# Ordering of TensorE writes against Vector and Scalar reads in the shared PSUM banks of the per-round softmax and slot pipeline

A Trainium2 kernel in raw Bass, reviewed for correctness before it was run.

## The reference

~~~python
import numpy as np
import jax
import jax.numpy as jnp
def _softmax(x, axis=-1):
    return jax.nn.softmax(x, axis=axis)
def _gelu(x):
    return jax.nn.gelu(x, approximate=True)
def _silu(x):
    return jax.nn.silu(x)
def _sigmoid(x):
    return jax.nn.sigmoid(x)
def _layernorm(x, axis=-1, eps=1e-05):
    m = jnp.mean(x, axis=axis, keepdims=True)
    v = jnp.var(x, axis=axis, keepdims=True)
    return (x - m) / jnp.sqrt(v + eps)
def _scatter_add(tgt, idx, src, axis=0):
    return tgt.at[idx].add(src)
def _segment_sum(src, seg, n):
    return jax.ops.segment_sum(src, seg, n)
kernel_name = 'mk_gnn_resnorm_d1_gnn_r8_cb563f'
def setup_inputs(seed: int=0):
    np.random.seed(seed)
    _w = jnp.asarray
    def _rec_inputs():
        import jax
        import jax.numpy as jnp
        _gk = jax.random.key(seed)
        x = -0.0008691 + 1 * jax.random.normal(jax.random.fold_in(_gk, 1), (12500, 128), jnp.float32)
        _s = jax.random.randint(jax.random.fold_in(_gk, 2), (100000,), 0, 12500, jnp.int32)
        _d = jax.random.randint(jax.random.fold_in(_gk, 3), (100000,), 0, 12500, jnp.int32)
        _loop = jnp.arange(12500, dtype=jnp.int32)
        src = jnp.concatenate([_s, _d, _loop])
        dst = jnp.concatenate([_d, _s, _loop])
        _o = jnp.argsort(dst, stable=True)
        src = src[_o]
        dst = dst[_o]
        return (x, src, dst)
    x, src, dst = _rec_inputs()
    def _L0_gnn_setup():
        import jax, jax.numpy as jnp
        import numpy as np
        N_NODES = 1250
        N_EDGES = 80000
        D_IN = 128
        D_OUT = 128
        key = jax.random.key(seed)
        ks = jax.random.split(key, 8)
        x = jax.random.normal(ks[0], (N_NODES, D_IN), dtype=jnp.float32)
        edge_index = jax.random.randint(ks[1], (2, N_EDGES), 0, N_NODES, dtype=jnp.int64)
        batch = jnp.zeros((N_NODES,), dtype=jnp.int64)
        s_in = 1.0 / np.sqrt(D_IN)
        s_out = 1.0 / np.sqrt(D_OUT)
        W_lin = jax.random.uniform(ks[2], (D_OUT, D_IN), jnp.float32, -s_in, s_in)
        b_lin = jax.random.uniform(ks[3], (D_OUT,), jnp.float32, -s_in, s_in)
        W_gate = jax.random.uniform(ks[4], (1, D_IN), jnp.float32, -s_in, s_in)
        b_gate = jax.random.uniform(ks[5], (1,), jnp.float32, -s_in, s_in)
        W_out = jax.random.uniform(ks[6], (D_OUT, D_OUT), jnp.float32, -s_out, s_out)
        b_out = jax.random.uniform(ks[7], (D_OUT,), jnp.float32, -s_out, s_out)
        return {'x': x, 'edge_index': edge_index, 'batch': batch, 'W_lin': W_lin, 'b_lin': b_lin, 'W_gate': W_gate, 'b_gate': b_gate, 'W_out': W_out, 'b_out': b_out}
    _L0_gnn_all = _L0_gnn_setup()
    _L0_gnn_in = {k: v for k, v in _L0_gnn_all.items() if k in ('W_lin', 'b_lin', 'W_gate', 'b_gate', 'W_out', 'b_out')}
    del _L0_gnn_all
    return {'x': x, 'src': src, 'dst': dst, 'L0_gnn_W_lin': _L0_gnn_in['W_lin'], 'L0_gnn_b_lin': _L0_gnn_in['b_lin'], 'L0_gnn_W_gate': _L0_gnn_in['W_gate'], 'L0_gnn_b_gate': _L0_gnn_in['b_gate'], 'L0_gnn_W_out': _L0_gnn_in['W_out'], 'L0_gnn_b_out': _L0_gnn_in['b_out']}
def reference(x, src, dst, L0_gnn_W_lin, L0_gnn_b_lin, L0_gnn_W_gate, L0_gnn_b_gate, L0_gnn_W_out, L0_gnn_b_out):
    import jax
    import jax.numpy as jnp
    def _L0_gnn_ref(x, edge_index, batch, W_lin, b_lin, W_gate, b_gate, W_out, b_out):
        import jax, jax.numpy as jnp
        import numpy as np
        N_NODES = 1250
        N_EDGES = 80000
        D_IN = 128
        D_OUT = 128
        row, col = (edge_index[0], edge_index[1])
        n = x.shape[0]
        messages = x[col]
        gate = messages @ W_gate.T + b_gate
        h = messages @ W_lin.T + b_lin
        g = gate[:, 0]
        seg_max = jax.ops.segment_max(g, row, num_segments=n)
        e = jnp.exp(g - seg_max[row])
        denom = jax.ops.segment_sum(e, row, num_segments=n) + 1e-16
        attn = (e / denom[row])[:, None]
        pooled = jax.ops.segment_sum(attn * h, row, num_segments=n)
        return pooled @ W_out.T + b_out
    edge_index = jnp.stack([src, dst])
    batch0 = jnp.zeros((12500,), jnp.int32)
    x = _layernorm(x + _L0_gnn_ref(x, edge_index, batch0, L0_gnn_W_lin, L0_gnn_b_lin, L0_gnn_W_gate, L0_gnn_b_gate, L0_gnn_W_out, L0_gnn_b_out), axis=-1)
    return x
_drawn_inputs = setup_inputs
def setup_inputs(seed=0):
    import zlib
    import numpy as np
    out = dict(_drawn_inputs(seed))
    spreads = {}
    factors = {}
    for name, (base, spread) in spreads.items():
        noise = np.random.default_rng([zlib.crc32(name.encode()), seed]).standard_normal(out[name].shape)
        drawn = base * np.exp(spread * noise) if base else spread * noise
        out[name] = jnp.asarray(drawn.astype(out[name].dtype))
    for name, factor in factors.items():
        out[name] = (out[name] * factor).astype(out[name].dtype)
    return out
~~~

## The kernel before

This version failed with a data race:

~~~text
PsumBankConflict: PSUM bank conflict (core 0): PE WRITE(bank5) and the earlier DVE READ(bank5) both use PSUM bank 5, partitions 0-31, and nothing orders them: the earlier instruction is DVE instruction #802 and engine PE is only synchronized with DVE instructions through #801. Two engines may not access one 2048-byte PSUM bank within the same 32-partition quadrant at the same time, reads included and whether or not their bytes overlap (here partitions 0-127 on DVE and 0-127 on PE): the bank is one single-ported RAM per partition and the hardware does not arbitrate. On trn2 the NEFF runs to completion and NRT reports TRAINIUM_NC_ERROR_TYPE_PSUM_COLLISION (NRT_EXEC_COMPLETED_WITH_ERR, code 1004), a colliding read can return corrupted data and a colliding Activation or DVE write is mostly dropped; measured for every pairing of a PE write, an Activation read or write and a DVE read or write in one block, clean across quadrants and across banks. Order the two with a semaphore wait, or put them on different banks. (neuron-cc's scheduler fences such pairs, in a pass concourse does not run; Tile serializes the accesses to each PSUM bank.)
[cut]
~~~

Parts that the change does not touch are left out, as marked.

~~~python
import numpy as np
import concourse.bass as bass
from concourse import mybir
from contextlib import ExitStack
F32 = mybir.dt.float32
BF16 = mybir.dt.bfloat16
I32 = mybir.dt.int32
ALU = mybir.AluOpType
ACT = mybir.ActivationFunctionType
AX = mybir.AxisListType
ENGINE = mybir.EngineType
P = 128
NODES, FEAT, EDGES = 12500, 128, 212500
BLOCKS = -(-NODES // P)
LAST_ROWS = NODES - (BLOCKS - 1) * P
DST_BITS, ROW_BITS, PLACE_BITS = 14, 14, 7
KEY_BASE = 0x40000000
DST_MASK, ROW_MASK, PLACE_MASK, BLOCK_MASK = (1 << DST_BITS) - 1, (1 << ROW_BITS) - 1, P - 1, 127
LAST_KEY = KEY_BASE | (BLOCKS * P - 1) << DST_BITS
LOG_COLS, LOG_ROWS = 8, 7
BIG = 7
LOG_BIG = LOG_COLS + LOG_ROWS
LOG_KEYS = LOG_BIG + 3
BCOLS = 1 << LOG_COLS
COLS = BIG * BCOLS
KEYS = P * COLS
HALF = COLS // 2
BANK = 512
PARTS = [(0, 4), (4, 7)]
LAG = 2
MAIN_COLS = 1656
REST_ROWS, REST_COLS = 14, 38
KEY_COLS = MAIN_COLS + REST_COLS
TAIL_ROWS = 16
T = 40
TILES = -(-EDGES // P)
CHUNKS = -(-TILES // T)
SLOTS = TILES + BLOCKS - 1
ROUNDS = -(-SLOTS // T)
RING = 5
WINDOW = 4
BATCH = 4
NB = T // BATCH
WIDTH = FEAT + 1
ROW = FEAT + 2
NODE_ROWS, NODE_COLS = 125, 100
TURN = 3
X_PARTS = 4
BATCHES = [(at, min(TURN, NODE_COLS - at)) for at in range(0, NODE_COLS, TURN)]
NEG = -1.0e30
FAR = 1.0e6
GB = 7
GROUPS = BLOCKS // GB
Z = 4
def check_shapes():
    assert P * MAIN_COLS + REST_ROWS * REST_COLS == EDGES and NODE_ROWS * NODE_COLS == NODES and EDGES < KEYS and EDGES % P
    assert CHUNKS * T * P < KEYS and (WINDOW - 1) * T >= BLOCKS - 1 and NODES < BLOCKS * P
    assert RING == WINDOW + 1 and SLOTS - 1 <= TILES - 1 + BLOCKS - 1
    assert KEY_COLS <= COLS and PARTS[1][0] * BCOLS <= MAIN_COLS and HALF == GB * FEAT and GB == 7
# ... lines 60 to 73 left out
def graph_attention(nc, x, src, dst, w_lin, b_lin, w_gate, b_gate, w_out, b_out, out):
    check_shapes()
    with ExitStack() as ctx:
        def sb(name, shape, dt=F32):
            return ctx.enter_context(nc.sbuf_tensor(name, shape, dt))
        def sem(name):
            return ctx.enter_context(nc.semaphore(name))
        table = nc.dram_tensor("node_table", (NODES, ROW), F32).ap()
        skeys = nc.dram_tensor("sorted_keys", (1 + KEYS + TAIL_ROWS * P,), I32).ap()
# ... lines 83 to 151 left out
        in_ring = T * ROW // (GB * FEAT)
        x_ring = [(c, k) for c in (CHUNKS - 5, CHUNKS - 4) for k in range(in_ring)]
        x_sort = [group_in(buf, k * HALF) for buf in (rows_a, rows_b) for k in range(2)]
        x_at = x_sort + [group_in(ring, c % RING * T * ROW + k * GB * FEAT) for c, k in x_ring]
# ... lines 156 to 163 left out
        bank = [ctx.enter_context(nc.psum_tensor(f"bank{k}", [P, 512], F32)) for k in range(8)]
# ... lines 165 to 180 left out
        sums_blank = sem("sums_blank")
        ends_ready, ended_summed, slots_placed = sem("ends_ready"), sem("ended_summed"), sem("slots_placed")
        rows_chosen, places_ready, drops_chosen, drops_ready = sem("rows_chosen"), sem("places_ready"), sem("drops_chosen"), sem("drops_ready")
        k3_loaded = [sem(f"k3_loaded{k}") for k in range(2)]
        k3_used = sem("k3_used")
        prep_done, prep_turned, prep_copied = sem("prep_done"), sem("prep_turned"), sem("prep_copied")
        rows_gathered = [sem(f"rows_gathered{k}") for k in range(RING)]
        gates_turned, run_max_done, tile_max_turned, carry_done, carry_turned = (
            sem("gates_turned"), sem("run_max_done"), sem("tile_max_turned"), sem("carry_done"), sem("carry_turned"))
        expo_done, expo_turned, weights_ready, rows_weighed = sem("expo_done"), sem("expo_turned"), sem("weights_ready"), sem("rows_weighed")
        spread_done, tiles_summed, sums_added = sem("spread_done"), sem("tiles_summed"), sem("sums_added")
        x_in, x_biased = [sem(f"x_in{k}") for k in range(3)], sem("x_biased")
# ... lines 193 to 212 left out
        def loop(engine, start, end):
            return nc.Fori(start, end, engines=[engine], hint_back_edge=True)
        block = ctx.enter_context(nc.Block())
        def group_of(a, g, parts):
# ... lines 217 to 222 left out
        def _(sp):
# ... lines 224 to 259 left out
            for g in range(len(x_sort)):
                load_x(g)
            for c in range(1, CHUNKS):
                sp.wait_ge(k3_used, c)
                load_chunk(c)
# ... lines 265 to 276 left out
        def _(pool):
# ... lines 278 to 282 left out
            pool.memset(sums, 0.0).then_inc(sums_blank, 1)
            for c in range(CHUNKS):
                pool.wait_ge(prep_copied, c + 1)
                if c >= RING:
# ... lines 287 to 307 left out
        def _(act):
# ... lines 309 to 316 left out
            act.wait_ge(wc_ready, 1)
            act.activation(wcg[:, 0:FEAT], bank[5][:, 0:P], ACT.Copy).then_inc(wc_copied, 1)
            for c in range(TURN):
                act.activation(row_bias[:, c, 0:FEAT], bank[5][0:1, P:2 * P], ACT.Copy)
            act.wait_ge(weights_loaded, 16 * 6)
            act.activation(row_bias[:, :, FEAT], bg[:, 0:1].to_broadcast([1, TURN]), ACT.Copy)
            act.drain().then_inc(wc_copied, 1)
            def copy_nodes(b):
                at, n = BATCHES[b]
                act.wait_ge(nodes_turned, b + 1)
                if b >= 2:
                    act.wait_ge(nodes_mixed, b - 1)
                act.activation(nodes_t[b % 2][:, 0:n * NODE_ROWS], bank[b % 2][:, 0:n * NODE_ROWS], ACT.Copy).then_inc(nodes_copied, 1)
            def keep_rows(b):
                at, n = BATCHES[b]
                act.wait_ge(nodes_mixed, b + 1)
                act.activation(node_rows[:, at:at + n, 1:ROW],
                               bank[2 + b % 2][0:NODE_ROWS, 0:n * WIDTH].rearrange("p (n f) -> p n f", f=WIDTH), ACT.Copy).then_inc(rows_kept, 1)
            copy_nodes(0)
            for b in range(len(BATCHES)):
                if b + 1 < len(BATCHES):
                    copy_nodes(b + 1)
                keep_rows(b)
            for k, back, g, _ in turning:
                into = rows_a if back else turn_a
                for ps, at, n, filled in banks_of(k, back, g):
                    act.wait_ge(turned[g], filled)
                    act.activation(into[:, at:at + n], ps[:, 0:n], ACT.Copy).then_inc(turn_copied[g], 1)
            def copy_prep(c):
                act.wait_ge(prep_turned, c + 1)
                act.activation(gather_at[c % 2][:, :], prep_ps, ACT.Copy)
                act.activation(tile_pen[c % 2][:, :], tile_pen_ps, ACT.Copy)
                act.drain().then_inc(prep_copied, 1)
            def keep_drops(n):
                act.wait_ge(drops_chosen, n + 1)
                if n >= 2:
                    act.wait_ge(sums_added, slots_upto(n - 1) + 2 * BATCH)
                act.activation(drops[n % 2][:, :], drop_ps, ACT.Exp).then_inc(drops_ready, 1)
            def weigh(c):
                act.wait_ge(expo_turned, c + 1)
                act.activation(weights[c % 2][:, :], expo_ps, ACT.Exp).then_inc(weights_ready, 1)
                keep_drops(c)
                act.wait_ge(weights_ready, c + 1)
                for t in range(-(-tiles_of(c) // BATCH) * BATCH):
                    row = chunk_rows[c % RING][:, t, 0:WIDTH]
                    last = act.activation(row, row, ACT.Copy, scale=weights[c % 2][:, t:t + 1])
                    if t % BATCH == BATCH - 1:
                        last.then_inc(rows_weighed, 1)
            copy_prep(0)
            for c in range(CHUNKS):
                if c + 1 < CHUNKS:
                    copy_prep(c + 1)
                weigh(c)
            for n in range(CHUNKS, ROUNDS):
                keep_drops(n)
            act.activation(warm[:, :], eps_col[:, :], ACT.Sqrt)
            def take_root(g):
                act.wait_ge(var_ready, g + 1)
                act.activation(std[g % 2][:, :], mean_var[g % 2][:, :, 1], ACT.Sqrt, bias=eps_col[:, 0:1]).then_inc(std_ready, 1)
            def normalise(g):
                act.wait_ge(norm_ready, g + 1)
                for c in range(GB):
                    act.activation(x_at[g][:, c, :], mixed[g % Z][:, c, :], ACT.Identity,
                                   scale=inv_std[g % 2][:, c:c + 1], bias=shift[g % 2][:, c:c + 1])
                act.drain().then_inc(out_ready, 1)
            take_root(0)
            for g in range(GROUPS):
                if g + 1 < GROUPS:
                    take_root(g + 1)
                normalise(g)
        @block.tensor
        def _(pe):
            pe.wait_ge(weights_loaded, 16 * 6)
            pe.wait_ge(consts_ready, 1)
            pe.nop(nofuse=True)
            pe.transpose(bank[4][:, 0:P], wo_sb[:, :], ident[:, :]).then_inc(wo_turned, 1)
            pe.wait_ge(wo_copied, 1)
            pe.matmul(bank[5][:, 0:P], lhsT=wl_sb[:, :], rhs=wo_t[:, :], start=True, stop=True)
            pe.matmul(bank[5][0:1, P:2 * P], lhsT=bl_col[:, :], rhs=wo_t[:, :], start=True, stop=True).then_inc(wc_ready, 1)
            def turn_nodes(b):
                at, n = BATCHES[b]
                if b >= 2:
                    pe.wait_ge(nodes_copied, b - 1)
                for q in range(X_PARTS):
                    if at <= q * NODE_COLS // X_PARTS < at + n:
                        pe.wait_ge(x_loaded[q], 16)
                for c in range(n):
                    last = pe.transpose(bank[b % 2][:, c * NODE_ROWS:(c + 1) * NODE_ROWS], node_x[:, at + c, :],
                                        ident[0:NODE_ROWS, 0:NODE_ROWS])
                last.then_inc(nodes_turned, 1)
            def mix_nodes(b):
                at, n = BATCHES[b]
                pe.wait_ge(nodes_copied, b + 1)
                if b >= 2:
                    pe.wait_ge(rows_kept, b - 1)
                pe.matmul(bank[2 + b % 2][0:NODE_ROWS, 0:n * WIDTH], lhsT=ones[0:1, 0:NODE_ROWS],
                          rhs=row_bias[:, 0:n, :].rearrange("p n f -> p (n f)"), start=True, stop=False)
                for c in range(n):
                    last = pe.matmul(bank[2 + b % 2][0:NODE_ROWS, c * WIDTH:(c + 1) * WIDTH],
                                     lhsT=nodes_t[b % 2][:, c * NODE_ROWS:(c + 1) * NODE_ROWS], rhs=wcg[:, :], start=False, stop=c == n - 1)
                last.then_inc(nodes_mixed, 1)
            pe.wait_ge(wc_copied, 1)
            turn_nodes(0)
            for b in range(len(BATCHES)):
                if b + 1 < len(BATCHES):
                    turn_nodes(b + 1)
                mix_nodes(b)
            pe.wait_ge(rows_kept, len(BATCHES))
            for k, back, g, steps in turning:
                if back:
                    from_ = (turn_a, turn_b)[min(k - LOG_COLS, LOG_ROWS) % 2]
                else:
                    from_ = (rows_a, rows_b)[max(0, k - LOG_BIG) % 2]
                pe.wait_ge(steps_done[g], steps)
                for ps, at, n, _ in banks_of(k, back, g):
                    for q in range(0, n, P):
                        last = pe.transpose(ps[:, q:q + P], from_[:, at + q:at + q + P], ident[:, :])
                    last.then_inc(turned[g], 1)
            def turn_prep(n):
                if n < CHUNKS:
                    pe.wait_ge(prep_done, n + 1)
                    if n > 0:
                        pe.wait_ge(prep_copied, n)
                    pe.nop(nofuse=True)
                    pe.transpose(prep_ps, dst_f[:, :], ident[0:T, 0:T])
                    pe.transpose(tile_pen_ps, pen_tile[n % 2][:, P - 1:P], ident[0:T, 0:T]).then_inc(prep_turned, 1)
                pe.wait_ge(ends_ready, n + 1)
                if n > 0:
                    pe.wait_ge(places_ready, n)
                pe.nop(nofuse=True)
                for k in range(WINDOW):
                    last = pe.matmul(ended_ps, lhsT=ones[0:T, :], rhs=ended[:, k, :], start=k == 0, stop=k == WINDOW - 1)
                last.then_inc(ended_summed, 1)
            def turn_softmax(c):
                pe.wait_ge(rows_gathered[c % RING], 16 * sum(tiles_of(d) for d in range(c % RING, c + 1, RING)))
                pe.nop(nofuse=True)
                pe.transpose(gate_rows, chunk_rows[c % RING][:, :, ROW - 1], ident[:, :]).then_inc(gates_turned, 1)
                pe.wait_ge(run_max_done, c + 1)
                pe.nop(nofuse=True)
                pe.transpose(tile_max_ps, run_max[:, P - 1:P], ident[0:T, 0:T]).then_inc(tile_max_turned, 1)
                pe.wait_ge(carry_done, c + 1)
                pe.nop(nofuse=True)
                pe.transpose(carry_ps, carry[0:1, 0:T], ident[0:1, 0:1]).then_inc(carry_turned, 1)
                pe.wait_ge(expo_done, c + 1)
                pe.nop(nofuse=True)
                pe.transpose(expo_ps, expo[:, :], ident[0:T, 0:T]).then_inc(expo_turned, 1)
            def choose_rows(n):
                pe.wait_ge(slots_placed, n + 1)
                pe.nop(nofuse=True)
                for k in range(WINDOW):
                    last = pe.matmul(rows_ps, lhsT=row_f[k][:, :], rhs=chosen[n % 2][:, k, :], start=k == 0, stop=k == WINDOW - 1)
                last.then_inc(rows_chosen, 1)
            def choose_drops(n):
                if n > 0:
                    pe.wait_ge(drops_ready, n)
                for k in range(WINDOW):
                    last = pe.matmul(drop_ps, lhsT=drop_x[k][:, :], rhs=chosen[n % 2][:, k, :], start=k == 0, stop=k == WINDOW - 1)
                last.then_inc(drops_chosen, 1)
            def weighed_for(n, b):
                whole = sum(-(-tiles_of(c) // BATCH) for c in range(min(n, CHUNKS)))
                return whole + (min(b + 1, -(-tiles_of(n) // BATCH)) if n < CHUNKS else 0)
            def sum_slots(n):
                for b in range(batches_of(n)):
                    pe.wait_ge(spread_done, batches_upto(n) + b + 1)
                    pe.wait_ge(rows_weighed, weighed_for(n, b))
                    pe.wait_ge(sums_added, slots_upto(n) + (b + 1) * BATCH)
                    if b % 2 == 0:
                        pe.nop(nofuse=True)
                        many = min(2, batches_of(n) - b) * BATCH
                        got = nc.values_load_multi_w_load_instructions(
                            pe_at[n % 2][0:1, b * BATCH:b * BATCH + many], engines=[mybir.EngineType.PE], min_val=0,
                            max_val=(RING * T - 1) * ROW, skip_runtime_bounds_check_because="a tile's place in the ring")[1]
                    for u in range(BATCH):
                        slot = (b % 2) * BATCH + u
                        last = pe.matmul(tile_ps(slot), lhsT=spread[:, slot, :], rhs=ring[:, bass.ds(got[slot], WIDTH)],
                                         start=True, stop=True)
                    last.then_inc(tiles_summed, 1)
            turn_prep(0)
            choose_rows(0)
            for n in range(ROUNDS):
                if n + 1 < ROUNDS:
                    turn_prep(n + 1)
                if n < CHUNKS:
                    turn_softmax(n)
                choose_drops(n)
                if n + 1 < ROUNDS:
                    choose_rows(n + 1)
                sum_slots(n)
        @block.vector
        def _(dve):
            dve.memset(zero_key[:, :], 0).then_inc(zero_ready, 1)
            dve.memset(rows_a[:, :], as_float(LAST_KEY))
            dve.memset(ones[:, :], 1.0)
            dve.memset(eps_col[:, :], 1e-5)
            dve.memset(carry[:, :], NEG)
            dve.wait_ge(iotas_ready, 1)
            dve.tensor_copy(iota_row[:, :], iota_i[:, :])
            dve.tensor_copy(part_idx[:, :], part_idx_i[:, :])
            dve.memset(bit_i[:, 0:1], 1)
            dve.drain()
            dve.tensor_scalar(ident[:, :], iota_row[:, :], part_idx[:, 0:1], None, ALU.is_equal)
            dve.memset(ends[:, :], -FAR)
            for k in range(WINDOW):
                dve.memset(row_f[k][:, :], 0.0)
                dve.memset(drop_x[k][:, :], 0.0)
            for m in range(WINDOW):
                for k in range(WINDOW):
                    dve.tensor_scalar(window_at[:, m, k:k + 1], part_idx[0:T, :], float((k - m + WINDOW - 1) % WINDOW * T), None, ALU.add)
            dve.tensor_scalar(base_rows[:, :], iota_row[:, 0:T], float((WINDOW - 1) * T), float(P), ALU.add, ALU.mult)
            dve.tensor_scalar(base_cols[:, :], iota_row[0:1, 0:T], float((WINDOW - 1) * T), float(WIDTH), ALU.add, ALU.mult)
            for k in range(LOG_ROWS):
                dve.tensor_scalar(bit_i[:, k + 1:k + 2], part_idx_i[:, :], k, 1, ALU.logical_shift_right, ALU.bitwise_and)
            dve.drain()
            dve.tensor_scalar(signs[:, :], bit_i[:, :], 2.0, -1.0, ALU.mult, ALU.add)
            dve.drain().then_inc(consts_ready, 1)
            dve.tensor_tensor(flips[:, :], signs[:, 1:], signs[:, 0:LOG_ROWS], ALU.mult)
            keys_i = rows_a.ap().bitcast(I32)
            dve.wait_ge(src_loaded, 32)
            dve.wait_ge(dst_loaded, 32)
            for here in ((slice(0, P), slice(0, MAIN_COLS)), (slice(0, REST_ROWS), slice(MAIN_COLS, KEY_COLS))):
                dve.tensor_scalar(part_i[here], src_i[here], DST_BITS, KEY_BASE, ALU.logical_shift_left, ALU.bitwise_or)
                dve.drain()
                dve.tensor_tensor(keys_i[here], part_i[here], dst_i[here], ALU.bitwise_or)
            dve.drain()
            def prepare(c):
                k3c, par = k3[c % 2], c % 2
                dve.wait_ge(k3_loaded[par], 48 * (c // 2 + 1))
                own = k3c[:, 1, :]
                dve.tensor_scalar(node_i[:, :, :], k3c[:, :, :], DST_BITS, None, ALU.logical_shift_right)
                dve.tensor_scalar(dst_r[:, :], own, DST_MASK, None, ALU.bitwise_and)
                dve.tensor_scalar(row_r[:, :], own, DST_BITS, ROW_MASK, ALU.logical_shift_right, ALU.bitwise_and)
                dve.tensor_scalar(prev_place_i[:, :], k3c[:, 0, 0:1], DST_BITS, PLACE_MASK, ALU.logical_shift_right, ALU.bitwise_and)
                dve.tensor_scalar(block_i[:, :], k3c[:, 1, P - 1:P], DST_BITS + PLACE_BITS, BLOCK_MASK, ALU.logical_shift_right, ALU.bitwise_and)
                dve.drain().then_inc(k3_used, 1)
                if c > 0:
                    dve.wait_ge(prep_turned, c)
                    dve.wait_ge(rows_chosen, c)
                dve.tensor_copy(node_f[:, :, :], node_i[:, :, :])
                dve.tensor_copy(dst_f[:, :], dst_r[:, :])
                dve.tensor_copy(row_f[c % WINDOW][:, :], row_r[:, :])
                dve.tensor_copy(prev_place[par][:, :], prev_place_i[:, :])
                dve.tensor_copy(block_f[:, :], block_i[:, :])
                dve.drain()
                dve.tensor_scalar(pen_tile[par][:, :], node_f[:, 1, :], node_f[:, 0, 0:1], NEG, ALU.not_equal, ALU.mult)
                dve.tensor_tensor(pen[par][:, :, :], node_f[:, 1:2, :].to_broadcast([T, 2, P]), node_f[:, 0:3:2, :], ALU.not_equal)
                dve.tensor_scalar(ends[:, c % WINDOW:c % WINDOW + 1], block_f[:, :], part_idx[0:T, 0:1], float(c * T), ALU.add, ALU.add)
                dve.drain()
                dve.tensor_scalar(pen[par][:, :, :], pen[par][:, :, :], NEG, None, ALU.mult)
                dve.tensor_scalar(goes_on[par][:, :], pen_tile[par][:, 0:1], 0.0, None, ALU.is_equal)
                dve.drain().then_inc(prep_done, 1)
            def find_ended(n):
                if n >= CHUNKS:
                    dve.memset(ends[:, n % WINDOW:n % WINDOW + 1], FAR)
                    dve.drain()
                if n > 0:
                    dve.wait_ge(ended_summed, n)
                dve.scalar_tensor_tensor(ended[:, :, :], ends[:, :].unsqueeze(2).to_broadcast([T, WINDOW, T]), float(-n * T),
                                         iota_row[0:T, 0:T].unsqueeze(1).to_broadcast([T, WINDOW, T]), ALU.add, ALU.is_lt).then_inc(ends_ready, 1)
            def place_slots(n):
                first = (n - (WINDOW - 1)) % RING * T
                dve.wait_ge(ended_summed, n + 1)
                if n >= 2:
                    dve.wait_ge(drops_chosen, n - 1)
                at = ended_ps
                dve.tensor_tensor(chosen[n % 2][:, :, :], at[0:T, :].unsqueeze(1).to_broadcast([T, WINDOW, T]),
                                  window_at[:, n % WINDOW, :].unsqueeze(2).to_broadcast([T, WINDOW, T]), ALU.is_equal)
                dve.drain().then_inc(slots_placed, 1)
                dve.scalar_tensor_tensor(slot_rows[n % 2][:, :], at, float(-P), base_rows[:, :], ALU.mult, ALU.add)
                dve.scalar_tensor_tensor(dve_at[n % 2][:, :], at[0:1, :], float(-WIDTH), base_cols[:, :], ALU.mult, ALU.add)
                dve.tensor_scalar(place[:, :], at[0:1, :], float(first), None, ALU.add)
                dve.tensor_scalar(wraps[:, :], at[0:1, :], float(first), float(RING * T), ALU.add, ALU.is_ge)
                dve.drain()
                dve.scalar_tensor_tensor(slot_cols[:, :], wraps[:, :], float(-RING * T), place[:, :], ALU.mult, ALU.add)
                dve.drain()
                dve.tensor_scalar(pe_at[n % 2][:, :], slot_cols[:, :], float(ROW), None, ALU.mult)
            def find_places(n):
                dve.wait_ge(rows_chosen, n + 1)
                dve.tensor_tensor(places[n % 2][:, :], rows_ps, slot_rows[n % 2][:, :], ALU.subtract)
                dve.drain().then_inc(places_ready, 1)
            rows, turns = (rows_a, rows_b), (turn_a, turn_b)
            done = [0, 0]
            def after_last(g):
                if done[g]:
                    dve.wait_ge(steps_done[g], done[g])
            def step_ends(g, ins):
                ins.then_inc(steps_done[g], 1)
                done[g] += 1
            def exchange_mirrored(g, a, b, k):
                va, vb = (v[:, cols_of(g)].rearrange("p (a t j) -> p a t j", t=2, j=1 << (k - 1)) for v in (a, b))
                after_last(g)
                dve.tensor_tensor(vb[:, :, 0, :], va[:, :, 0, :], va[:, :, 1, ::-1], ALU.min)
                step_ends(g, dve.tensor_tensor(vb[:, :, 1, :], va[:, :, 0, ::-1], va[:, :, 1, :], ALU.max))
            def exchange(g, a, b, s):
                va, vb = (v[:, cols_of(g)].rearrange("p (a t j) -> p a t j", t=2, j=1 << s) for v in (a, b))
                after_last(g)
                dve.tensor_tensor(vb[:, :, 0, :], va[:, :, 0, :], va[:, :, 1, :], ALU.min)
                step_ends(g, dve.tensor_tensor(vb[:, :, 1, :], va[:, :, 0, :], va[:, :, 1, :], ALU.max))
            def exchange_big(g, a, b, s):
                va, vb = (v[:, :].rearrange("p (b c) -> p b c", c=BCOLS) for v in (a, b))
                after_last(g)
                blocks = range(*PARTS[g])
                for n in blocks:
                    mate = n + (1 << s)
                    if not n >> s & 1 and mate < BIG:
                        dve.tensor_tensor(vb[:, n, :], va[:, n, :], va[:, mate, :], ALU.min)
                        ins = dve.tensor_tensor(vb[:, mate, :], va[:, n, :], va[:, mate, :], ALU.max)
                    elif not n >> s & 1:
                        ins = dve.tensor_copy(vb[:, n, :], va[:, n, :])
                step_ends(g, ins)
            def sign_of(k, n):
                return 1 if k == LOG_KEYS or n >> (k - LOG_BIG) & 1 else -1
            def set_signs(g, k):
                after_last(g)
                if k < LOG_BIG:
                    c = k - LOG_COLS
                    ins = dve.tensor_scalar(rows_a[:, cols_of(g)], rows_a[:, cols_of(g)], flips[:, c:c + 1], None, ALU.mult)
                elif k == LOG_BIG:
                    for n in range(*PARTS[g]):
                        here = rows_a[:, n * BCOLS:(n + 1) * BCOLS]
                        ins = dve.tensor_scalar(here, here, signs[:, LOG_ROWS:], float(sign_of(k, n)), ALU.mult, ALU.mult)
                else:
                    for n in range(*PARTS[g]):
                        if sign_of(k, n) != sign_of(k - 1, n):
                            here = rows_a[:, n * BCOLS:(n + 1) * BCOLS]
                            ins = dve.tensor_scalar(here, here, -1.0, None, ALU.mult)
                step_ends(g, ins)
            def short_phases():
                n = 0
                for k in range(1, LOG_COLS):
                    for s in reversed(range(k)):
                        for g in range(2):
                            if s == k - 1:
                                exchange_mirrored(g, rows[n % 2], rows[1 - n % 2], k)
                            else:
                                exchange(g, rows[n % 2], rows[1 - n % 2], s)
                        n += 1
                assert n % 2 == 0
            def sort_step(g, k, kind, n):
                if kind == "signs":
                    set_signs(g, k)
                elif kind == "big":
                    exchange_big(g, rows[n % 2], rows[1 - n % 2], k - LOG_BIG - 1 - n)
                elif kind == "turned":
                    if n == 0:
                        dve.wait_ge(turn_copied[g], 4 * (k - LOG_COLS - 1) + 2)
                    exchange(g, turns[n % 2], turns[1 - n % 2], min(k - LOG_COLS, LOG_ROWS) - 1 - n)
                else:
                    if n == 0 and k > LOG_COLS:
                        dve.wait_ge(turn_copied[g], 4 * (k - LOG_COLS - 1) + 4)
                    if k == LOG_COLS and n == 0:
                        exchange_mirrored(g, rows[0], rows[1], k)
                    else:
                        exchange(g, rows[n % 2], rows[1 - n % 2], LOG_COLS - 1 - n)
            def by_turns(steps, lag):
                for n in range(len(steps) + lag):
                    if n < len(steps):
                        sort_step(0, *steps[n])
                    if n >= lag:
                        sort_step(1, *steps[n - lag])
            short_phases()
            def kinds(k, lengths):
                return [(k, kind, n) for kind, length in lengths for n in range(length)]
            def in_rows(k):
                return kinds(k, (("rows", LOG_COLS),)) + kinds(k + 1, (("signs", 1), ("big", max(0, k + 1 - LOG_BIG))))
            by_turns(kinds(LOG_COLS, (("signs", 1),)), LAG)
            for k in range(LOG_COLS, LOG_KEYS - 1):
                by_turns(in_rows(k), LAG)
                by_turns(kinds(k + 1, (("turned", min(k + 1 - LOG_COLS, LOG_ROWS)),)), LAG)
            by_turns(kinds(LOG_KEYS - 1, (("rows", LOG_COLS),)), LAG)
            set_signs(0, LOG_KEYS)
            for g in range(2):
                after_last(g)
            for n in range(BIG - 4):
                a0, a1, b0, b1 = (v[:, m * BCOLS:(m + 1) * BCOLS] for v in (rows_a, rows_b) for m in (n, n + 4))
                dve.tensor_tensor(b0, a0, a1, ALU.min)
                dve.tensor_tensor(b1, a0, a1, ALU.max)
            alone = slice((BIG - 4) * BCOLS, 4 * BCOLS)
            step_ends(0, dve.tensor_copy(rows_b[:, alone], rows_a[:, alone]))
            dve.drain().then_inc(steps_done[1], 2)
            done[1] += 2
            big = kinds(LOG_KEYS, (("big", LOG_KEYS - LOG_BIG),))[1:]
            by_turns(big, LAG)
            last_turned, last_rows = kinds(LOG_KEYS, (("turned", LOG_ROWS),)), kinds(LOG_KEYS, (("rows", LOG_COLS),))
            for g, steps in ((0, last_turned), (1, last_turned[:LAG + 1]), (0, last_rows), (1, last_turned[LAG + 1:] + last_rows[:1])):
                for step in steps:
                    sort_step(g, *step)
            prepare(0)
            find_ended(0)
            for step in last_rows[1:]:
                sort_step(1, *step)
            assert done == [all_steps, all_steps]
            dve.wait_ge(sums_blank, 1)
            dve.drain().then_inc(sums_added, 2 * BATCH)
            def softmax(c):
                par = c % 2
                dve.wait_ge(gates_turned, c + 1)
                dve.tensor_tensor_scan(run_max[:, :], pen[par][:, 0, :], gate_rows, NEG, ALU.add, ALU.max)
                dve.drain().then_inc(run_max_done, 1)
                dve.wait_ge(prep_copied, c + 1)
                dve.wait_ge(tile_max_turned, c + 1)
                dve.tensor_tensor_scan(carry[0:1, 1:T + 1], tile_pen[par][:, :], tile_max_ps, carry[0:1, 0:1], ALU.add, ALU.max)
                dve.drain().then_inc(carry_done, 1)
                dve.wait_ge(carry_turned, c + 1)
                dve.tensor_copy(carry_col[:, :], carry_ps)
                dve.tensor_copy(carry[0:1, 0:1], carry[0:1, T:T + 1])
                dve.drain()
                dve.scalar_tensor_tensor(run_max2[:, :], pen_tile[par][:, :], carry_col[:, 0:1], run_max[:, :], ALU.add, ALU.max)
                dve.drain()
                dve.tensor_tensor_scan(seg_max[:, ::-1], pen[par][:, 1, ::-1], run_max2[:, ::-1], NEG, ALU.add, ALU.max)
                dve.drain()
                dve.tensor_tensor(expo[:, :], gate_rows, seg_max[:, :], ALU.subtract)
                dve.scalar_tensor_tensor(drop[:, :], carry_col[:, :], seg_max[:, 0:1], goes_on[par][:, :], ALU.subtract, ALU.mult)
                dve.drain()
                if c >= 1:
                    dve.wait_ge(drops_chosen, c)
                dve.tensor_scalar(drop_x[c % WINDOW][:, :], iota_row[0:T, :], prev_place[par][:, 0:1], drop[:, 0:1], ALU.is_equal, ALU.mult)
                dve.drain().then_inc(expo_done, 1)
# ... lines 734 to 745 left out
            def add_slots(n, at, first_half):
                end = batches_of(n)
                for b in range(0, 2) if first_half else range(2, end + 2):
                    if b < end and b % 2 == 0:
                        dve.nop(nofuse=True)
                        at.update(slot_values(n, b))
                    if b >= 2:
# ... lines 753 to 764 left out
            for n in range(ROUNDS):
                if n + 1 < CHUNKS:
                    prepare(n + 1)
                if n + 1 < ROUNDS:
                    find_ended(n + 1)
                at = {}
                add_slots(n, at, True)
                if n < CHUNKS:
                    softmax(n)
                if n + 1 < ROUNDS:
                    place_slots(n + 1)
                if n < CHUNKS:
                    dve.wait_ge(weights_ready, n + 1)
                dve.wait_ge(drops_ready, n + 1)
                add_slots(n, at, False)
                if n + 1 < ROUNDS:
# ... lines 781 to 808 left out
_INS = ['x', 'src', 'dst', 'L0_gnn_W_lin', 'L0_gnn_b_lin', 'L0_gnn_W_gate', 'L0_gnn_b_gate', 'L0_gnn_W_out', 'L0_gnn_b_out']
def kernel(**inputs):
# ... lines 811 to 814 left out
    for name in _INS:
        a = np.ascontiguousarray(inputs[name])
        arrays[f"in_{name}"] = a
        args.append(nc.dram_tensor(f"in_{name}", a.shape, mybir.dt.from_np(a.dtype), kind="ExternalInput").ap())
    out = nc.dram_tensor("out_0", (NODES, FEAT), F32, kind="ExternalOutput").ap()
# ... lines 820 to 823 left out
~~~

## The change

The change makes sure that no engine is still reading a shared PSUM bank when TensorE next writes it. `slots_placed` is now raised after all the Vector reads of `ended_ps`, so `choose_rows` cannot start on that bank early. The `expo_ps` transpose waits for the previous round's read of `drop_ps`, and `choose_drops` waits until ScalarE has taken `expo_ps`. Nothing that is computed changes.

~~~diff
--- before.py
+++ after.py
@@ -458,18 +458,24 @@
                 pe.nop(nofuse=True)
                 pe.transpose(carry_ps, carry[0:1, 0:T], ident[0:1, 0:1]).then_inc(carry_turned, 1)
                 pe.wait_ge(expo_done, c + 1)
                 pe.nop(nofuse=True)
+                if c > 0:
+                    pe.wait_ge(drops_ready, c)
+                    pe.nop(nofuse=True)
                 pe.transpose(expo_ps, expo[:, :], ident[0:T, 0:T]).then_inc(expo_turned, 1)
             def choose_rows(n):
                 pe.wait_ge(slots_placed, n + 1)
                 pe.nop(nofuse=True)
                 for k in range(WINDOW):
                     last = pe.matmul(rows_ps, lhsT=row_f[k][:, :], rhs=chosen[n % 2][:, k, :], start=k == 0, stop=k == WINDOW - 1)
                 last.then_inc(rows_chosen, 1)
             def choose_drops(n):
+                if n < CHUNKS:
+                    pe.wait_ge(weights_ready, n + 1)
                 if n > 0:
                     pe.wait_ge(drops_ready, n)
+                pe.nop(nofuse=True)
                 for k in range(WINDOW):
                     last = pe.matmul(drop_ps, lhsT=drop_x[k][:, :], rhs=chosen[n % 2][:, k, :], start=k == 0, stop=k == WINDOW - 1)
                 last.then_inc(drops_chosen, 1)
             def weighed_for(n, b):
@@ -579,14 +585,13 @@
                     dve.wait_ge(drops_chosen, n - 1)
                 at = ended_ps
                 dve.tensor_tensor(chosen[n % 2][:, :, :], at[0:T, :].unsqueeze(1).to_broadcast([T, WINDOW, T]),
                                   window_at[:, n % WINDOW, :].unsqueeze(2).to_broadcast([T, WINDOW, T]), ALU.is_equal)
-                dve.drain().then_inc(slots_placed, 1)
                 dve.scalar_tensor_tensor(slot_rows[n % 2][:, :], at, float(-P), base_rows[:, :], ALU.mult, ALU.add)
                 dve.scalar_tensor_tensor(dve_at[n % 2][:, :], at[0:1, :], float(-WIDTH), base_cols[:, :], ALU.mult, ALU.add)
                 dve.tensor_scalar(place[:, :], at[0:1, :], float(first), None, ALU.add)
                 dve.tensor_scalar(wraps[:, :], at[0:1, :], float(first), float(RING * T), ALU.add, ALU.is_ge)
-                dve.drain()
+                dve.drain().then_inc(slots_placed, 1)
                 dve.scalar_tensor_tensor(slot_cols[:, :], wraps[:, :], float(-RING * T), place[:, :], ALU.mult, ALU.add)
                 dve.drain()
                 dve.tensor_scalar(pe_at[n % 2][:, :], slot_cols[:, :], float(ROW), None, ALU.mult)
             def find_places(n):
~~~

## The check

The check is the build for the chip, then a run in the instruction-level simulator with its race detector on. The run must end, and the outputs must be finite and agree with the reference within bounds. The ways it can end:

A. it passes
B. a data race: two accesses to the same memory (SBUF, PSUM or DRAM) that nothing orders, a PSUM bank conflict among them
C. a semaphore race: a wait that different increments can meet, or an increment or clear that is not ordered with a wait and can change what the wait sees
D. deadlock or hang: instructions wait on each other for ever, whether the build finds the cycle, the simulator stops, or the run times out
E. NaN or inf turns up in an output or on the way
F. wrong values: finite, but they differ from the reference by more than the check allows
G. a read of memory that was never written or still holds another tile's data, or an access out of bounds
H. the build refuses the kernel: no space, an operand or instruction that the hardware rules do not allow, or a check of the builder such as low-precision accumulation
I. the chip stops the program with an error

## The review, before the run

**The reported pair, bank 5.** DVE #801 is most likely the `chosen` instruction before the old drain carrying `slots_placed`, and #802 the `slot_rows` read of `at = ended_ps`. The PE write is then `rows_ps` in `choose_rows(0)`.

All five reads of `at` now precede `dve.drain().then_inc(slots_placed, 1)`: `chosen`, `slot_rows`, `dve_at`, `place` and `wraps`. Later instructions read only SBUF. The moved drain still separates `place`/`wraps` from `slot_cols`. `slots_placed` still rises once per round, matching `wait_ge(slots_placed, n + 1)`.

In the other direction, `turn_prep(n)` waits `places_ready >= n`. So `find_places(n-1)` has read `rows_ps` before `ended_ps` is rewritten.

**`expo_ps` and `drop_ps`.** The new waits imply that these two share a bank read by ScalarE.
- `choose_drops(n)` waits `weights_ready >= n + 1`, and that increment sits on the activation that reads `expo_ps`.
- The transpose in `turn_softmax(c)` waits `drops_ready >= c`, which covers `keep_drops(c-1)`. DVE's own `drops_ready` wait in round c-1, before it signals `expo_done` for c, already implied this.
- For n = 42 and 43 there is no expo write, and `drops_ready >= n` orders successive drop writes.

**Deadlock.** In round c the chain is:
1. `expo_done` releases the PE transpose and `expo_turned`.
2. ACT raises `weights_ready`.
3. PE runs `choose_drops`, and ACT runs `keep_drops`.

ACT reaches `weigh(c)` after `copy_prep(c+1)`, whose `prep_turned` comes from `turn_prep(c+1)`, earlier in the same PE round. `keep_drops(c)` needs `sums_added` for rounds up to c-2, and DVE completes c-1 before `softmax(c)`. `place_slots(n+1)` waits `drops_chosen >= n`, meaning `choose_drops(n-1)`, from the previous PE round. No cycle appears. `weights_ready` reaches 42 = CHUNKS, and the wait is guarded by `n < CHUNKS`.

**`gate_rows`, `tile_max_ps`, `carry_ps`.** PE and DVE alternate through `run_max_done`, `tile_max_turned`, `carry_done`, `carry_turned` and `expo_done`. DVE reads none of these three between signalling and the answering wait. This is safe even if all three share a bank.

**`prep_ps`, `tile_pen_ps`.** The rewrite waits `prep_copied >= n`, raised by an ACT drain. PE does not wait for `copy_prep(c+1)` before `turn_softmax(c)`, so this bank must hold neither gate nor expo outputs. It is not the `ended_ps` bank: `turn_prep(0)` would then have conflicted before the reported failure.

**`tile_ps`, the place to trust least.** The wait `sums_added >= slots_upto(n) + (b + 1) * BATCH`, with 8 credited at the start, leaves DVE free to read batch b-1 while PE writes batch b. The two four-slot halves must therefore lie in different banks.

Two 129-column slots per bank need four banks. The other nine outputs then fit four banks as {ended, rows}, {expo, drop}, {prep, tile_pen} and {gate, tile_max, carry}. The waits just added match that grouping. The layout lines are left out, though, and the earlier run stopped before exercising them.

**SBUF reuse.**
- `chosen[n % 2]` is guarded by `drops_chosen >= n - 1`.
- `drop_x` is guarded by `drops_chosen >= c`.
- `row_f` is guarded by `rows_chosen >= c`.
- `expo` is guarded by DVE's own `weights_ready` wait.
- `pe_at[n % 2]` is rewritten only after round n-2's sums have been consumed.

**Accumulation.** Each group runs its four matmuls to completion before another starts in that bank. The Trainium skill's PSUM page says that a first matmul clears written-bits over the whole bank, not the data, so an earlier result sharing the bank stays readable.

**Initialised data and numerics.** The last chunk has 21 tiles and ACT scales 24; the spare ring rows hold finite data from five chunks earlier. `ended_ps` counts the window's tiles, `slot_rows` is block × 128, and the ring wraps at 200. All of this agrees with the reference's softmax grouped by `src`, and the change alters no value.

**Build.** The added `pe.nop(nofuse=True)` after multiple waits copies the pattern in `turn_prep`.

A 73%, B 14%, C 2%, D 3%, E 1%, F 4%, G 1%, H 1%, I 1%.

Forecast: A.

## The result

The version passed the check. It also gave the right result on a Trainium2 chip.

## Why

**`ended_ps` and `rows_ps`, the reported pair.** Before the change, `dve.drain().then_inc(slots_placed, 1)` came straight after the `chosen` instruction. Four more reads of `at = ended_ps` followed it: `slot_rows`, `dve_at`, `place` and `wraps`. `choose_rows(n)` on PE waits only for `slots_placed`, so its matmul into `rows_ps` could start while DVE still read `ended_ps`.

That fits the message: PE writes bank 5, and the earlier DVE read is one instruction past what PE has synchronized with. It also fits the other DVE reads of PSUM shown in `softmax`, which are drained and signalled before PE's next dependent write. That #802 is the `slot_rows` instruction is inferred, not counted, and so is that `ended_ps` and `rows_ps` share bank 5, since the layout lines are left out.

Now all five reads precede `slots_placed`. The moved drain still separates `place` and `wraps` from `slot_cols`, and nothing between the old and new positions reads `chosen`. In the other direction, `turn_prep(n)` waits `places_ready` at n, so `rows_ps` has been read before the next `ended_ps` matmul. The earlier failing run shows what the slip costs: a release placed after the first read instead of the last.

**`expo_ps` and `drop_ps`.**
- `choose_drops(n)` now waits `weights_ready` at n + 1, and the activation that reads `expo_ps` carries that increment.
- The transpose into `expo_ps` waits `drops_ready` at c, which covers `keep_drops(c - 1)`. This second order already held: DVE's `dve.wait_ge(drops_ready, n + 1)` in round c - 1 precedes its `expo_done` for c.

**No cycle from the new waits.** In `weigh(c)` the `weights_ready` activation stands before `keep_drops(c)`. PE can therefore pass its wait, run `choose_drops(c)` and raise `drops_chosen`, which `keep_drops(c)` needs. Three small slips would hang; none was run:
- With the two ACT steps swapped, ACT's `keep_drops(c)` would wait for `drops_chosen` at c + 1 while PE's `choose_drops(c)` waited for `weights_ready` at c + 1.
- Without `if n < CHUNKS`, round n = 42 would want 43 increments of `weights_ready`, and only 42 exist.
- A wait for `drops_ready` at c + 1 in `turn_softmax(c)` would need `choose_drops(c)`, which stands later on PE.

**`tile_ps`.** `sum_slots` waits `slots_upto(n) + (b + 1) * BATCH` against a starting credit of `2 * BATCH` = 8. That lets PE write batch b while DVE reads batch b - 1, so slots 0–3 and 4–7 must not share a bank. Four slots of 129 columns make 516, more than 512, so each half needs two banks. Every round has an even number of batches (10, and 38 slots in the last also make 10), so the halves also alternate across rounds. The pass shows that the left-out layout respects this.

**Addresses in `pe_at`.** The final write of `place_slots` has no drain of its own. For n up to 42, `turn_prep(n + 1)` on PE waits for `places_ready` at n + 1, which follows a drain in `find_places(n)`, before `sum_slots(n)`. In the last round no shown line settles it: the order can come through `spread_done` or `sums_added`, whose increments in the rounds are left out.

**Numbers.** No operand or formula changes. The groups shown in the round pipeline start with `start=True`, and the Trainium skill's page on PSUM says this clears written-bits over the bank but not data. `gate_rows` can thus be read again after the later transposes even if they write other columns of its bank.

**Not settled.** The message from the run before shows one conflict and is cut there, so nothing shows whether the moved drain alone would have passed, or whether `expo_ps` and `drop_ps` really share a bank.

## On a chip

A race-detector pass rests on the simulator's model of order, so it leaves open whether the silicon accepts the same overlap; the Trainium skill's page on PSUM says real collisions end with error 1004 and can corrupt reads. Here the run on the Trainium2 chip gave the right result; that does not by itself rule out a collision under other timing. Speed on the chip is not shown.

## The review in hindsight

The forecast was right. The deciding step was "All five reads of `at` now precede `dve.drain().then_inc(slots_placed, 1)`", together with the reverse order through `places_ready`. It tied the reported DVE read to code and checked both directions of the shared bank.

The deadlock step was also sound. It placed `weights_ready` before `keep_drops` in ACT's order and counted 42 increments against the guarded wait.

One gap is real. The review covers reuse of `pe_at[n % 2]` but not whether its write, which follows the moved signal and has no drain after it in `place_slots`, is ordered before PE loads it. The shown lines answer this for all rounds but the last: `turn_prep(n + 1)` waits `places_ready` at n + 1, after a drain in `find_places(n)`.

The bank grouping it offered, such as {expo, drop}, was a guess from the waits. The pass is consistent with it but does not confirm it.

## What to carry to other kernels

When one engine releases a PSUM bank to another, check that the signal fires only after the last read of anything in that bank has completed, not after the first result the other engine needs. The run before failed on a DVE read that PE's synchronization stopped just short of, and the version with the signal moved behind all the reads passed. When waits are added to fix such a race, place each against the other engine's program order and check its count in the last trips, where one side may stop producing increments.
